# A change to a kernel

A Trainium2 kernel in raw Bass. Each change is traced through the code before it is run; then its result is given, and at the end why.

## The inputs

From the reference program:

~~~python
kernel_name = 'mk_decoder_postln_d2_seqx_r4_2741c6'
~~~

The reference program's inputs, by name, type and shape:

~~~text
x: float32 [2, 1024, 256]
ctx_1024: float32 [2, 77, 256]
L0_attn_q_w1: float32 [256, 1024]
L0_attn_q_b1: float32 [1024]
L0_attn_q_w2: float32 [1024, 256]
L0_attn_q_b2: float32 [256]
L0_attn_k_w1: float32 [256, 1024]
L0_attn_k_b1: float32 [1024]
L0_attn_k_w2: float32 [1024, 256]
L0_attn_k_b2: float32 [256]
L0_attn_v_w1: float32 [256, 1024]
L0_attn_v_b1: float32 [1024]
L0_attn_v_w2: float32 [1024, 256]
L0_attn_v_b2: float32 [256]
L0_attn_proj_w: float32 [256, 256]
L0_attn_proj_b: float32 [256]
L0_xattn_Wq: float32 [1024, 256]
L0_xattn_Wk: float32 [256, 256]
L0_xattn_Wv: float32 [256, 256]
L0_xattn_Wo: float32 [256, 1024]
L0_ffn_gate_w: float32 [8, 256]
L0_ffn_w_gate: float32 [8, 256, 352]
L0_ffn_w_up: float32 [8, 256, 352]
L0_ffn_w_down: float32 [8, 352, 256]
L0_ffn_sw_gate: float32 [256, 704]
L0_ffn_sw_up: float32 [256, 704]
L0_ffn_sw_down: float32 [704, 256]
L1_attn_ln_w: float32 [256]
L1_attn_ln_b: float32 [256]
L1_attn_w_slow: float32 [256, 3088]
L1_attn_w_out: float32 [1024, 256]
L1_xattn_w_concat: float32 [256, 256]
L1_ffn_w1_w: float32 [1024, 256]
L1_ffn_w1_s: float32 [1024]
L1_ffn_w2_w: float32 [1024, 256]
L1_ffn_w2_s: float32 [1024]
L1_ffn_h1_w: float32 [1024, 1024]
L1_ffn_h1_s: float32 [1024]
L1_ffn_h2_w: float32 [1024, 1024]
L1_ffn_h2_s: float32 [1024]
L1_ffn_w3_w: float32 [256, 1024]
L1_ffn_w3_s: float32 [256]
~~~

## The kernel

This version passes the check below. Parts that the changes do not touch are left out, as marked.

~~~python
from contextlib import ExitStack
import concourse.bass as bass
from concourse import mybir
F32 = mybir.dt.float32
F32R = mybir.dt.float32r
ALU = mybir.AluOpType
ACT = mybir.ActivationFunctionType
AX = mybir.AxisListType
P = 128
B, N, D = 2, 1024, 256
T = B * N
NT = T // P
KD = D // P
G = 4
GT = NT // G
GW = T // G
NH = 16
HD = D // NH
HID = 1024
KH = HID // P
S = 77
FL = NH * S
FB = -(-FL // P)
E, F = 8, 352
NE = E + 2
EPS = 1e-5
ds = bass.ds
class Ctx:
    def __init__(self, nc, stack):
        self.nc, self.stack = nc, stack
    def sb(self, name, shape, dt=F32):
        return self.stack.enter_context(self.nc.sbuf_tensor(name, shape, dt))
    def ps(self, name, shape, dt=F32):
        return self.stack.enter_context(self.nc.psum_tensor(name, shape, dt))
    def sems(self, *names):
        return [self.stack.enter_context(self.nc.semaphore(n)) for n in names]
def ring(per_loop, i, j, depth):
    return per_loop * i + max(0, j - depth + 1)
def self_attention_qkv(nc, glob, w, scr):
    with ExitStack() as stack:
# ... lines 41 to 48 left out
        full = c.sb("qkv_full", [P, GW])
# ... lines 50 to 52 left out
        loaded, h_ready, h_done, o_ready, o_done, parts_ready, st0, st1 = c.sems(
            "a_loaded", "a_h_ready", "a_h_done", "a_o_ready", "a_o_done", "a_parts_ready", "a_st0", "a_st1")
        stored = [st0, st1]
        V = glob["V"]
        NLOAD = 16 * 12
        with nc.Block() as block:
            @block.sync
            def _(sp):
# ... lines 61 to 66 left out
                sp.dma_start(b2v[:], w["b2v"].to_broadcast([P, D])).then_inc(loaded, 16)
                sp.dma_start(glob["X"][:], w["x"].rearrange("(t p) d -> p t d", p=P)).then_inc(glob["x_loaded"], 16)
# ... lines 69 to 80 left out
            def _(pe):
                pe.wait_ge(loaded, NLOAD)
                with pe.Fori(0, G) as t:
                    def up(br):
                        for m in range(KH):
                            j = br * KH + m
                            pe.wait_ge(h_done, ring(3 * KH, t, j, 4))
                            for k in range(KD):
                                mm = pe.matmul(hb[:, j % 4], w1[:, br, k, m * P:m * P + P],
                                               xT[:, k, ds(t * GW, GW)], start=k == 0, stop=k == KD - 1)
                            mm.then_inc(h_ready, 1)
                    def down(br):
                        pe.wait_ge(h_done, 3 * KH * t + (br + 1) * KH)
                        for u in range(2 if br < 2 else GT):
                            j = 2 * br + u
                            pe.wait_ge(o_done, ring(8, t, j, 2))
                            for k in range(KH):
                                if br < 2:
                                    mm = pe.matmul(ob[:, j % 2], w2[:, br, k, u * P:u * P + P],
                                                   hid[:, br, k], start=k == 0, stop=k == KH - 1)
                                else:
                                    mm = pe.matmul(ob[:, j % 2, 0:D], hid[:, br, k, u * P:u * P + P],
                                                   w2[:, br, k], start=k == 0, stop=k == KH - 1)
                            mm.then_inc(o_ready, 1)
# ... lines 105 to 111 left out
            def _(act):
                act.wait_ge(loaded, NLOAD)
                with act.Fori(0, G) as t:
                    for j in range(3 * KH):
                        br, m = j // KH, j % KH
                        act.wait_ge(h_ready, 3 * KH * t + j + 1)
                        act.activation(hid[:, br, m], hb[:, j % 4], ACT.Gelu,
                                       bias=b1[:, br, m:m + 1]).then_inc(h_done, 1)
            @block.vector
            def _(dve):
                dve.memset(V[:, :, :, HD:HD + 1], 1.0)
                dve.wait_ge(loaded, NLOAD)
                with dve.Fori(0, G) as t:
                    for j in range(8):
                        if j < 4:
                            br, mt = j // 2, j % 2
                            dve.drain()
                            dve.wait_ge(o_ready, 8 * t + j + 1)
                            dve.tensor_scalar(full[:], ob[:, j % 2], b2[:, br, mt:mt + 1], None,
                                              ALU.add).then_inc(o_done, 1)
                            dve.drain()
                            dve.wait_ge(stored[j % 2], 16 * (2 * t + j // 2))
                            dve.tensor_copy(parts[:, j % 2, 0], full[:])
                            dve.drain()
                            dve.tensor_tensor(parts[:, j % 2, 1], full[:], parts[:, j % 2, 0].bitcast(F32),
# ... lines 137 to 143 stand in the diff
            @block.gpsimd
            def _(pool):
                pool.memset(glob["ident"][:], 0.0)
                pool.drain()
                pool.affine_select(out=glob["ident"][:], in_=glob["ident"][:], compare_op=ALU.not_equal,
                                   fill=1.0, base=0, pattern=[[-1, P]], channel_multiplier=1)
                pool.memset(glob["mhalf"][:], -0.5)
# ... lines 151 to 192 stand in the diff
                sp.wait_ge(const_ready, 1)
                def load(n, p):
                    for part in range(2):
                        for k in (part, part + 2):
                            sp.dma_start(qs[k * HD:(k + 1) * HD, p].bitcast(F32),
                                         scr["qk"][0, part, ds(n * HD, HD), :]).then_inc(ld[p], 16)
                        for k in (2 * part, 2 * part + 1):
                            sp.dma_start(ks[k * HD:(k + 1) * HD, p].bitcast(F32),
                                         scr["qk"][1, part, ds(n * HD, HD), :]).then_inc(ld[p], 16)
                    sp.dma_start(qs[4 * HD:KR, p].bitcast(F32), zero[:].bitcast(F32)).then_inc(ld[p], 16)
                def maxima(n, p):
                    sp.wait_ge(nmp_ready, n + 1)
# ... lines 205 to 357 stand in the diff
        pe.wait_ge(s["tb_done"], ring(per, g, k, 2))
        for st in range(GT):
            t = pe.transpose(tb[:, k, st * P:st * P + P], xs[:, st, k * P:k * P + P], ident[:])
        t.then_inc(s["tb_ready"], 1)
def stage_group(pool, s, g, xs, src, per=2):
    pool.wait_ge(s["tb_ready"], per * g)
    pool.tensor_copy(xs[:], src[:, ds(g * GT, GT), :]).then_inc(s["xs_ready"], 1)
def rstd_group(pool, s, n, mv, rstd, glob, k):
    eps, mhalf = glob["eps"], glob["mhalf"]
    pool.wait_ge(s["mv_ready"], n)
    pool.tensor_tensor(rstd[:], mv[:, :, 1], eps[:].to_broadcast([P, k]), ALU.add)
    pool.drain()
    pool.tensor_tensor(rstd[:], rstd[:], mhalf[:].to_broadcast([P, k]), ALU.pow).then_inc(s["rstd_ready"], 1)
# ... lines 371 to 378 left out
def attention_out(nc, glob, w):
    with ExitStack() as stack:
        c = Ctx(nc, stack)
        xs = c.sb("c_xs", [P, GT, D])
# ... lines 383 to 386 left out
        st6 = c.sb("c_st6", [P, GT, 6])
        mv = c.sb("c_mv", [P, GT, 2])
        rstd = c.sb("c_rstd", [P, GT])
        tb = c.ps("c_tb", [P, 2, 512])
        acc = c.ps("c_acc", [P, 4, 512])
        names = ["loaded", "xs_ready", "tb_ready", "tb_done", "acc_ready", "acc_done", "mv_ready", "rstd_ready"]
        s = dict(zip(names, c.sems(*["c_" + n for n in names])))
        X, ident = glob["X"], glob["ident"]
        with nc.Block() as block:
            @block.sync
            def _(sp):
                sp.dma_start(pw[:], w["proj_w"].rearrange("(k p) n -> p k n", p=P)).then_inc(s["loaded"], 16)
                sp.dma_start(pb[:], w["proj_b"].to_broadcast([P, D])).then_inc(s["loaded"], 16)
# ... lines 400 to 406 stand in the diff
                pe.wait_ge(s["loaded"], 32)
                with pe.Fori(0, G) as g:
                    turn_group(pe, s, g, xs, tb, ident)
                    pe.wait_ge(s["tb_done"], 2 * g + 2)
                    for st in range(GT):
                        pe.wait_ge(s["acc_done"], GT * g)
                        for k in range(KD):
                            mm = pe.matmul(acc[:, st, 0:D], xT[:, k, st * P:st * P + P], pw[:, k],
                                           start=k == 0, stop=k == KD - 1)
                        mm.then_inc(s["acc_ready"], 1)
            @block.scalar
            def _(act):
                with act.Fori(0, G) as g:
                    for k in range(KD):
                        act.wait_ge(s["tb_ready"], KD * g + k + 1)
                        act.copy(xT[:, k], tb[:, k]).then_inc(s["tb_done"], 1)
            @block.vector
            def _(dve):
                dve.wait_ge(s["loaded"], 32)
                with dve.Fori(0, G) as g:
                    dve.drain()
                    for st in range(GT):
                        dve.wait_ge(s["acc_ready"], GT * g + st + 1)
                        dve.tensor_tensor(r[:, st], acc[:, st, 0:D], pb[:], ALU.add).then_inc(s["acc_done"], 1)
                    dve.drain()
                    dve.tensor_tensor(r[:], r[:], X[:, ds(g * GT, GT), :], ALU.add)
                    stats(dve, s, lambda i: r[:, i], st6, mv, GT)
                    dve.wait_ge(s["rstd_ready"], g + 1)
                    for st in range(GT):
                        dve.tensor_scalar(X[:, ds(g * GT + st, 1), :].rearrange("p a d -> p (a d)"), r[:, st],
                                          mv[:, st, 0:1], rstd[:, st:st + 1], ALU.subtract, ALU.mult)
def cross_attention(nc, glob, w, scr, first):
    tag = "e" if first else "h"
    scale = 64.0 ** -0.5 if first else float(HD) ** -0.5
    with ExitStack() as stack:
        c = Ctx(nc, stack)
        keys = c.sb(tag + "_keys", [P, B, KD, FL])
        vals = c.sb(tag + "_vals", [P, B, FB, D])
        X, ident = glob["X"], glob["ident"]
        BS = B * S
        LAST = FL - (FB - 1) * P
        with ExitStack() as inner:
            d = Ctx(nc, inner)
            cT = d.sb(tag + "_cT", [P, KD, BS])
            loaded, kv_ready, kv_done, m_ready, m_done, o_ready, o_done, stored, back, zeroed = d.sems(
                *[tag + "p_" + n for n in ("loaded", "kv_ready", "kv_done", "m_ready", "m_done", "o_ready",
                                           "o_done", "stored", "back", "zeroed")])
            if first:
# ... lines 455 to 459 left out
                vstage = d.sb("e_vstage", [S, B, NH, D])
                kvb = d.ps("e_kvb", [P, 2, 512])
                mb = d.ps("e_mb", [P, 2, 512])
# ... lines 463 to 465 left out
                with nc.Block() as block:
# ... lines 467 to 482 left out
                    def _(pe):
                        pe.wait_ge(loaded, 80)
                        for kv, wt in enumerate((wk, wv)):
                            for mt in range(KD):
                                for k in range(KD):
                                    mm = pe.matmul(kvb[:, kv, mt * BS:(mt + 1) * BS], wt[:, k, mt * P:mt * P + P],
                                                   cT[:, k], start=k == 0, stop=k == KD - 1)
                            mm.then_inc(kv_ready, 1)
                        pe.wait_ge(kv_done, 2)
                        for rt in range(KH):
                            for half in range(2):
# ... lines 494 to 498 left out
                                for k in range(KD):
                                    mm = pe.matmul(mb[:, half, k * BS:(k + 1) * BS], wq[rows, rt, k * P:k * P + P],
                                                   kvT[rows, 0, tile], start=True, stop=True)
                                mm.then_inc(m_ready, 1)
                                if j >= 4:
                                    pe.wait_ge(o_done, j - 3)
                                for b in range(B):
                                    mm = pe.matmul(vb[0:S, 2 * (rt % 2) + half, b * D:(b + 1) * D],
                                                   kvT[rows, 1, tile, b * S:(b + 1) * S], wo[rows, rt],
                                                   start=True, stop=True)
                                mm.then_inc(o_ready, 1)
# ... lines 510 to 524 left out
                    def _(act):
                        for j in range(2 * KH):
                            h = head(j // 2, j % 2)
                            act.wait_ge(o_ready, j + 1)
                            act.copy(vstage[:, :, h], vb[0:S, 2 * (j // 2 % 2) + j % 2]
                                     .rearrange("p (b d) -> p b d", b=B)).then_inc(o_done, 1)
            else:
                wc = d.sb("h_wc", [P, KD, D])
                vb = d.ps("h_vb", [P, 2, 512])
                with nc.Block() as block:
                    @block.sync
                    def _(sp):
                        sp.dma_start(wc[:], w["WcT"].rearrange("(k p) n -> p k n", p=P)).then_inc(loaded, 16)
                        sp.wait_ge(zeroed, 1)
                        for h in range(NH):
                            r0 = (h % 8) * HD
                            sp.dma_start(keys[r0:r0 + HD, :, h // 8, h * S:(h + 1) * S],
                                         w["ctxT"][h * HD:(h + 1) * HD].rearrange("r (b s) -> r b s", b=B))\
                              .then_inc(loaded, 16)
                    @block.vector
                    def _(dve):
                        dve.memset(keys[:], 0.0).then_inc(zeroed, 1)
                        for j in range(B * FB):
                            b, blk = j // FB, j % FB
                            rows = P if blk < FB - 1 else LAST
                            dve.wait_ge(o_ready, j + 1)
                            dve.tensor_copy(vals[0:rows, b, blk], vb[0:rows, j % 2, 0:D]).then_inc(o_done, 1)
                    @block.tensor
                    def _(pe):
                        pe.wait_ge(loaded, 16 * (NH + 1))
                        for j in range(B * FB):
                            b, blk = j // FB, j % FB
                            rows = P if blk < FB - 1 else LAST
                            if j >= 2:
                                pe.wait_ge(o_done, j - 1)
                            for k in range(KD):
                                mm = pe.matmul(vb[0:rows, j % 2, 0:D], keys[:, b, k, blk * P:blk * P + rows],
                                               wc[:, k], start=k == 0, stop=k == KD - 1)
                            mm.then_inc(o_ready, 1)
        xs = c.sb(tag + "_xs", [P, GT, D])
# ... lines 565 to 568 left out
        mx = c.sb(tag + "_mx", [P, 2, NH])
# ... lines 570 to 578 left out
        s = dict(zip(names, c.sems(*[tag + "_" + n for n in names])))
# ... lines 580 to 586 left out
        with nc.Block() as block:
            @block.gpsimd
            def _(pool):
                with pool.Fori(0, G) as g:
                    stage_group(pool, s, g, xs, X, PER)
                    rstd_group(pool, s, g + 1, mv, rstd, glob, GT)
            @block.tensor
            def _(pe):
                with pe.Fori(0, G) as g:
                    b = g // 2
                    def scores(st):
                        pe.wait_ge(s["d_ready"], GT * g + st)
                        for group in products:
                            for i, (a, z, k) in enumerate(group):
                                mm = pe.matmul(sc[:, a:z], xT[:, k, st * P:st * P + P],
# ... lines 602 to 607 left out
                    for st in range(GT):
# ... lines 609 to 621 left out
                        for blk in range(FB):
                            rows = P if blk < FB - 1 else LAST
                            mm = pe.matmul(acc[:, st % 2, 0:D], pT[0:rows, blk],
# ... lines 625 to 694 left out
def mixture_of_experts(nc, glob, w):
    FT = -(-F // P)
    FP = [min(P, F - P * i) for i in range(FT)]
    with ExitStack() as stack:
        c = Ctx(nc, stack)
        xs = c.sb("f_xs", [P, GT, D])
        XT = c.sb("f_XT", [P, KD, T])
# ... lines 702 to 730 left out
        X, ident = glob["X"], glob["ident"]
# ... lines 732 to 735 left out
                def load(e, p):
                    sp.dma_start(wgu[:, p], w["w_gu"][ds(e, 1)].rearrange("a u (k p) f -> p (a u) k f", p=P))\
                      .then_inc(wl[p], 16)
                    sp.dma_start(wd[:, p, 0:FT - 1], w["w_dn"][ds(e, 1), 0:(FT - 1) * P]
                                 .rearrange("a (k p) d -> p (a k) d", p=P)).then_inc(wl[p], 16)
                    sp.dma_start(wd[0:FP[-1], p, FT - 1], w["w_dn"][ds(e, 1), (FT - 1) * P:F]
                                 .rearrange("a p d -> p (a d)")).then_inc(wl[p], 16)
# ... lines 743 to 810 left out
            def _(act):
                with act.Fori(0, G) as g:
                    for k in range(KD):
                        act.wait_ge(s["tb_ready"], KD * g + k + 1)
                        act.copy(XT[:, k, ds(g * GW, GW)], tb[:, k]).then_inc(s["tb_done"], 1)
                    act.wait_ge(s["sub_ready"], 2 * g + 2)
                    act.activation(pe_[:], lg[:], ACT.Exp).then_inc(s["exp_ready"], 1)
                with act.Fori(0, NE) as e:
                    for j in range(HPE):
                        act.wait_ge(s["gu_ready"], HPE * e + j + 1)
                        act.wait_ge(s["h_done"], ring(HPE, e, j, 2))
                        n = FP[j % FT]
                        act.activation(sg[0:n, j % 2], gu[0:n, j % 2, 0], ACT.Silu).then_inc(s["sg_ready"], 1)
# ... lines 824 to 912 left out
def delta_rule(nc, glob, w):
    NP = NT // 2
    KW = HID // NH
    CH = 7
    with ExitStack() as stack:
# ... lines 918 to 947 left out
        X, ident = glob["X"], glob["ident"]
        def heads(a):
            return a.rearrange("p (h d) -> p h d", h=NH)
        with nc.Block() as block:
            @block.sync
            def _(sp):
                for k in range(KD):
                    sp.dma_start(ws[:, k], w["w_slow"][k * P:(k + 1) * P]).then_inc(s["loaded"], 16)
                sp.dma_start(wo[:], w["w_out"].rearrange("(k p) n -> p k n", p=P)).then_inc(s["loaded"], 16)
                sp.dma_start(lnw[:], w["ln_w"].to_broadcast([P, D])).then_inc(s["loaded"], 16)
                sp.dma_start(lnb[:], w["ln_b"].to_broadcast([P, D])).then_inc(s["loaded"], 16)
# ... lines 959 to 1054 left out
            def _(dve):
# ... lines 1056 to 1072 left out
                def positive(p):
                    n = 0
                    for j in range(2 * CH):
                        tm, q = j // CH, j % CH
# ... lines 1077 to 1086 left out
                def coefficients(p):
# ... lines 1088 to 1111 left out
                    dve.wait_ge(s["tb_ready"], 4 * p)
# ... lines 1113 to 1116 left out
                    dve.tensor_tensor(out[:, 1], out[:, 1], prod[:, 0], ALU.add).then_inc(s["o_ready"], 1)
                def residual(p):
                    dve.drain()
                    for tm in range(2):
                        dve.wait_ge(s["acc_ready"], 2 * p + tm + 1)
                        dve.scalar_tensor_tensor(out=r[:, tm], in0=tile(p, tm), scalar=2.0, in1=acc[:, tm, 0:D],
                                                 op0=ALU.mult, op1=ALU.add).then_inc(s["acc_done"], 1)
# ... lines 1124 to 1133 left out
def gated_mlp(nc, glob, w, y):
    with ExitStack() as stack:
        c = Ctx(nc, stack)
        xs = c.sb("i_xs", [P, GT, D])
# ... lines 1138 to 1154 left out
        s = dict(zip(names, c.sems(*["i_" + n for n in names])))
        X, ident = glob["X"], glob["ident"]
        NL = 16 * 7
        with nc.Block() as block:
            @block.sync
            def _(sp):
                for i, name in enumerate(("w1T", "w2T")):
                    sp.dma_start(wab[:, i], w[name].rearrange("(k p) n -> p k n", p=P)).then_inc(s["loaded"], 16)
                for i, name in enumerate(("h1T", "h2T")):
                    sp.dma_start(wh[:, i], w[name].rearrange("(k p) n -> p k n", p=P)).then_inc(s["loaded"], 16)
                sp.dma_start(w3[:], w["w3T"].rearrange("(k p) n -> p k n", p=P)).then_inc(s["loaded"], 16)
                sp.dma_start(sc[:], w["scales"]).then_inc(s["loaded"], 16)
                sp.dma_start(s3[:], w["w3_s"].to_broadcast([P, D])).then_inc(s["loaded"], 16)
                with sp.Fori(0, G) as g:
                    sp.wait_ge(s["y_ready"], g + 1)
                    sp.dma_start(y.rearrange("(t p) d -> p t d", p=P)[:, ds(g * GT, GT), :],
                                 X[:, ds(g * GT, GT), :]).then_inc(s["stored"], 16)
                sp.wait_ge(s["stored"], 16 * G)
            @block.gpsimd
            def _(pool):
                with pool.Fori(0, G) as g:
                    stage_group(pool, s, g, xs, X)
                    rstd_group(pool, s, g + 1, mv, rstd, glob, GT)
            @block.tensor
            def _(pe):
                pe.wait_ge(s["loaded"], NL)
                with pe.Fori(0, G) as g:
                    turn_group(pe, s, g, xs, tb, ident)
                    pe.wait_ge(s["tb_done"], 2 * g + 2)
                    for m in range(KH):
                        pe.wait_ge(s["ab_done"], ring(KH, g, m, 2))
                        for i in range(2):
                            for k in range(KD):
                                mm = pe.matmul(hb[:, 2 * (m % 2) + i], wab[:, i, k, m * P:m * P + P], xT[:, k],
                                               start=k == 0, stop=k == KD - 1)
                        mm.then_inc(s["ab_ready"], 1)
                    for layer in range(2):
# ... lines 1192 to 1195 left out
                        for m in range(KH):
                            pe.wait_ge(s["h_done"], ring(2 * KH, g, KH * layer + m, 4))
                            for k in range(KH):
                                mm = pe.matmul(hb[:, m % 4], wh[:, layer, k, m * P:m * P + P], h[:, layer, k],
                                               start=k == 0, stop=k == KH - 1)
                            mm.then_inc(s["h_ready"], 1)
                    pe.wait_ge(s["h_done"], 2 * KH * (g + 1))
                    for st in range(GT):
                        pe.wait_ge(s["acc_done"], ring(GT, g, st, 2))
                        for k in range(KH):
                            mm = pe.matmul(acc[:, st % 2, 0:D], h[:, 0, k, st * P:st * P + P], w3[:, k],
                                           start=k == 0, stop=k == KH - 1)
                        mm.then_inc(s["acc_ready"], 1)
            @block.scalar
            def _(act):
                act.wait_ge(s["loaded"], NL)
                with act.Fori(0, G) as g:
                    for k in range(KD):
                        act.wait_ge(s["tb_ready"], KD * g + k + 1)
                        act.copy(xT[:, k], tb[:, k]).then_inc(s["tb_done"], 1)
                    for m in range(KH):
                        act.wait_ge(s["ab_ready"], KH * g + m + 1)
                        act.wait_ge(s["ab_done"], ring(KH, g, m, 2))
                        act.activation(sg[:, m % 2], hb[:, 2 * (m % 2)], ACT.Silu, scale=sc[:, 0, m:m + 1])\
                           .then_inc(s["sg_ready"], 1)
                    for layer in range(2):
                        for m in range(KH):
                            act.wait_ge(s["h_ready"], 2 * KH * g + KH * layer + m + 1)
                            act.activation(h[:, 1 - layer, m], hb[:, m % 4], ACT.Gelu,
                                           scale=sc[:, 2 + layer, m:m + 1]).then_inc(s["h_done"], 1)
            @block.vector
            def _(dve):
                dve.wait_ge(s["loaded"], NL)
                with dve.Fori(0, G) as g:
                    for m in range(KH):
                        dve.wait_ge(s["sg_ready"], KH * g + m + 1)
                        dve.scalar_tensor_tensor(out=h[:, 0, m], in0=hb[:, 2 * (m % 2) + 1],
                                                 scalar=sc[:, 1, m:m + 1], in1=sg[:, m % 2], op0=ALU.mult,
                                                 op1=ALU.mult).then_inc(s["ab_done"], 1)
                    dve.drain()
                    for st in range(GT):
                        dve.wait_ge(s["acc_ready"], GT * g + st + 1)
                        dve.tensor_tensor(r[:, st], acc[:, st % 2, 0:D], s3[:], ALU.mult)\
                           .then_inc(s["acc_done"], 1)
                    dve.drain()
                    dve.tensor_tensor(r[:], r[:], X[:, ds(g * GT, GT), :], ALU.add)
                    stats(dve, s, lambda i: r[:, i], st6, mv, GT)
                    dve.wait_ge(s["rstd_ready"], g + 1)
                    for st in range(GT):
                        a = dve.tensor_scalar(X[:, ds(g * GT + st, 1), :].rearrange("p a d -> p (a d)"), r[:, st],
                                              mv[:, st, 0:1], rstd[:, st:st + 1], ALU.subtract, ALU.mult)
                    a.then_inc(s["y_ready"], 1)
def decoder(nc, a, y, scr):
    with ExitStack() as stack:
        c = Ctx(nc, stack)
        glob = {"X": c.sb("X", [P, NT, D]), "ident": c.sb("ident", [P, P]), "mhalf": c.sb("mhalf", [P, 1]),
                "eps": c.sb("eps", [P, 1])}
# ... lines 1253 to 1260 stand in the diff
        cross_attention(nc, glob, a, scr, True)
        mixture_of_experts(nc, glob, a)
        delta_rule(nc, glob, a)
        cross_attention(nc, glob, a, scr, False)
        gated_mlp(nc, glob, a, y)
def layouts(i, np):
    def t(a):
        return np.ascontiguousarray(a.T)
    def cols(v, k):
        return np.ascontiguousarray(v.reshape(k, P).T)
    o = {}
    x = i["x"].reshape(T, D)
    o["x"] = x
    o["xT"] = t(x)
    o["ctxT"] = np.ascontiguousarray(i["ctx_1024"].reshape(B * S, D).T)
# ... lines 1276 to 1284 left out
    o["WqR"] = np.ascontiguousarray(i["L0_xattn_Wq"].reshape(NH, 64, D)[order].reshape(HID, D))
    o["WoR"] = np.ascontiguousarray(i["L0_xattn_Wo"].T.reshape(NH, 64, D)[order].reshape(HID, D))
# ... lines 1287 to 1292 left out
    ws = i["L1_attn_w_slow"].reshape(D, NH, 3 * 64 + 1)
# ... lines 1294 to 1321 left out
~~~

## The check

Each version is built for the chip and then run in the instruction-level simulator with its race detector on. The run must end, and the outputs must be finite and agree with the reference within bounds. A version can fail by a data race, a semaphore race, a deadlock, NaN or inf, wrong values, a read of memory that it has not written, or a refusal by the build. The simulator fills memory that was never written with NaN and refuses most reads of bytes that still belong to an earlier tile. The race detector takes semaphore waits and drains, with what follows from them, as order. Queue order serves between TensorE's matmuls and transposes, except in the row-tile case below; on another engine it does not order a compute instruction's write after an earlier compute instruction's read, whatever the distance. It also counts as data races, when nothing orders them, two engines on one PSUM bank and 32-partition quadrant, reads included; two matmuls from different row tiles of one tiling mode into one bank and quadrant; and two Pool instructions in which different Q7 cores both read or both write the same 16 partitions, the cores being counted from each operand's start partition. A wait on an engine's compute instruction covers its earlier compute instructions. Most reads of SBUF or PSUM bytes last written under another tensor's name are refused, padding included.

## Change 1, to the kernel above

~~~diff
--- before.py
+++ after.py
@@ -137,7 +137,7 @@
                                               ALU.subtract).then_inc(parts_ready, 1)
                         else:
                             dve.wait_ge(o_ready, 8 * t + j + 1)
-                            v = V[:, ds(t * GT + j - 4, 1), :, 0:HD].rearrange("p a h d -> p (a h) d")
+                            v = V[:, ds(t // 2 * NH, NH), ds(t % 2 * GT + j - 4, 1), 0:HD].rearrange("p h a d -> p (h a) d")
                             dve.tensor_tensor(v, ob[:, j % 2, 0:D].rearrange("p (h d) -> p h d", h=NH),
                                               b2v[:].rearrange("p (h d) -> p h d", h=NH),
                                               ALU.add).then_inc(o_done, 1)
@@ -151,42 +151,63 @@
                 pool.memset(glob["eps"][:], EPS)
 def self_attention_heads(nc, glob, scr):
     NQ = N // P
+    VR = 66
+    VC = HD + 1
+    SB = 3
+    LAG = 4
+    LEAD = 8
     KR = 4 * HD + 2
     NLD = 16 * 9
     with ExitStack() as stack:
         c = Ctx(nc, stack)
-        qs = c.sb("at_qs", [KR, 2, N], F32R)
-        ks = c.sb("at_ks", [KR, 2, N], F32R)
+        qs = c.sb("at_qs", [KR, SB, N], F32R)
+        ks = c.sb("at_ks", [KR, SB, N], F32R)
         zero = c.sb("at_zero", [2, N], F32R)
-        vs = c.sb("at_vs", [P, 2, NQ, HD + 1])
-        probs = c.sb("at_probs", [P, 2, NQ, 512])
-        mx = c.sb("at_mx", [P, NQ, 2])
+        vs = c.sb("at_vs", [P, SB, NQ - 1, VR], F32R)
+        vs7 = c.sb("at_vs7", [P, SB, VR])
+        pfull = c.sb("at_pfull", [P, NQ - 1, 512])
+        pfull7 = c.sb("at_pfull7", [P, 2, 512])
+        phi = c.sb("at_phi", [P, 2, NQ - 1, 512], F32R)
+        plo = c.sb("at_plo", [P, 2, NQ - 1, 512], F32R)
+        olo = c.sb("at_olo", [P, NQ, VC])
+        osum = c.sb("at_osum", [P, NQ, VC])
+        mx = c.sb("at_mx", [P, SB, NQ, 2])
         nm = c.sb("at_nm", [P, NQ])
-        nmT = c.sb("at_nmT", [NQ, P])
         nmp = c.sb("at_nmp", [NQ, 2, P], F32R)
-        outT = c.sb("at_outT", [P, 512])
-        rc = c.sb("at_rc", [P, 4])
-        s1 = c.ps("at_s1", [P, 2, 512])
+        outT = c.sb("at_outT", [2 * VC, 2, 512])
+        rc = c.sb("at_rc", [P, NQ, 1])
+        s1 = c.ps("at_s1", [P, SB, 512])
         s2 = c.ps("at_s2", [P, 2, 512])
         pv = c.ps("at_pv", [P, 2, 512])
-        tm = c.ps("at_tm", [P, 512])
-        to = c.ps("at_to", [P, 512])
-        (ld0, ld1, mrow0, mrow1, s1_ready, s1_done, s2_ready, p_ready, v_ready, pv_ready, out_ready, to_ready,
-         to_done, nm_ready, tm_ready, nmp_ready, const_ready) = c.sems(
-            "b_ld0", "b_ld1", "b_mrow0", "b_mrow1", "b_s1_ready", "b_s1_done", "b_s2_ready", "b_p_ready",
+        turned = c.ps("at_turned", [P, 512])
+        ld = c.sems(*[f"b_ld{i}" for i in range(SB)])
+        mrow = c.sems(*[f"b_mrow{i}" for i in range(SB)])
+        (s1_ready, s1_done, s2_ready, p_ready, v_ready, pv_ready, out_ready, to_ready,
+         to_done, nm_ready, tm_ready, nmp_ready, const_ready, lo_pool, lo_dve) = c.sems(
+            "b_s1_ready", "b_s1_done", "b_s2_ready", "b_p_ready",
             "b_v_ready", "b_pv_ready", "b_out_ready", "b_to_ready", "b_to_done", "b_nm_ready", "b_tm_ready",
-            "b_nmp_ready", "b_const_ready")
-        ld, mrow = [ld0, ld1], [mrow0, mrow1]
+            "b_nmp_ready", "b_const_ready", "b_lo_pool", "b_lo_dve")
         V, ATT, ident = glob["V"], glob["ATT"], glob["ident"]
         NB = B * NH
+        to = turned[:, 0:NQ * 2 * VC].rearrange("p (k c) -> p k c", c=2 * VC)
+        tm = turned[0:NQ, NQ * 2 * VC:NQ * 2 * VC + P]
         def heads(eng, one):
-            one(0, 0, True, False)
-            one(1, 1, True, True)
-            with eng.Fori(1, NB // 2 - 1) as i:
-                one(2 * i, 0, True, True)
-                one(2 * i + 1, 1, True, True)
-            one(NB - 2, 0, True, True)
-            one(NB - 1, 1, False, True)
+            one((0, 0, 0))
+            with eng.Fori(0, (NB - 3) // SB) as i:
+                for k in range(1, SB + 1):
+                    one((SB * i + k, k % SB, i + k // SB))
+            for n in range(1 + (NB - 3) // SB * SB, NB):
+                one((n, n % SB, n // SB))
+        def after(h, d):
+            n, q, r = h
+            if isinstance(n, int) and n + d >= NB:
+                return None
+            return n + d, (q + d) % SB, r + (q + d) // SB
+        def first(h):
+            return isinstance(h[0], int) and h[0] == 0
+        def row_at(h, s):
+            a = after(h, 1 + (s + LEAD) // 16)
+            return (a, (s + LEAD) % 16) if a else None
         with nc.Block() as block:
             @block.sync
             def _(sp):
@@ -205,153 +226,212 @@
                     for part in range(2):
                         sp.dma_start(qs[4 * HD + part:4 * HD + part + 1, p].bitcast(F32)
                                      .rearrange("a (q r) -> a q r", r=P), nmp[:, part, :].bitcast(F32)).then_inc(mrow[p], 16)
-                load(0, 0)
-                load(1, 1)
+                def one(n, q):
+                    maxima(n + 1, (q + 1) % SB)
+                    sp.wait_ge(s2_ready, 16 * (n + 1))
+                    load(n + SB, q)
+                for n in range(SB):
+                    load(n, n)
                 maxima(0, 0)
-                with sp.Fori(0, NB // 2 - 1) as i:
-                    for p in range(2):
-                        n = 2 * i + p
-                        maxima(n + 1, 1 - p)
-                        sp.wait_ge(s2_ready, 16 * (n + 1))
-                        load(n + 2, p)
-                maxima(NB - 1, 1)
+                with sp.Fori(0, (NB - SB) // SB) as i:
+                    for q in range(SB):
+                        one(SB * i + q, q)
+                for n in range((NB - SB) // SB * SB, NB - SB):
+                    one(n, n % SB)
+                for n in range(NB - SB, NB - 1):
+                    maxima(n + 1, (n + 1) % SB)
             @block.tensor
             def _(pe):
                 pe.wait_ge(const_ready, 1)
-                def score_rows(n, p, u):
-                    qt, kh = u // 2, u % 2
+                def score_rows(h, u):
+                    n, q, r = h
+                    qt, kh, bank = u // 2, u % 2, (q + u) % SB
                     if u == 0:
-                        pe.wait_ge(ld[p], NLD * (n // 2 + 1))
-                    if isinstance(n, int) and n == 0:
-                        if u >= 2:
-                            pe.wait_ge(s1_done, u - 1)
-                    else:
-                        pe.wait_ge(s1_done, 16 * n + u - 1)
-                    pe.matmul(s1[:, u % 2], qs[:, p, qt * P:qt * P + P], ks[:, p, kh * 512:kh * 512 + 512],
+                        pe.wait_ge(ld[q], NLD * (r + 1))
+                    if not first(h):
+                        pe.wait_ge(s1_done, 16 * n + u - SB + 1)
+                    elif u >= SB:
+                        pe.wait_ge(s1_done, u - SB + 1)
+                    pe.matmul(s1[:, bank], qs[:, q, qt * P:qt * P + P], ks[:, q, kh * 512:kh * 512 + 512],
                               start=True, stop=True).then_inc(s1_ready, 1)
-                def turn_maxima(n):
-                    pe.wait_ge(nm_ready, n + 1)
-                    pe.transpose(tm[0:NQ, 0:P], nm[:], ident[:]).then_inc(tm_ready, 1)
-                def turn_out(n, qh):
-                    pe.wait_ge(out_ready, 2 * n + qh + 1)
-                    pe.wait_ge(to_done, 2 * n + qh)
-                    for st in range(4):
-                        t = pe.transpose(to[:, st * P:st * P + P], outT[:, st * P:st * P + P], ident[:])
+                def score_cols(h, s):
+                    n, q, r = h
+                    qh, kt = s // NQ, s % NQ
+                    if s == 0:
+                        pe.wait_ge(mrow[q], 32 * (r + 1))
+                    if not first(h):
+                        pe.wait_ge(p_ready, 16 * n + s - 1)
+                    elif s >= 2:
+                        pe.wait_ge(p_ready, s - 1)
+                    pe.matmul(s2[:, s % 2], ks[:, q, kt * P:kt * P + P], qs[:, q, qh * 512:qh * 512 + 512],
+                              start=True, stop=True).then_inc(s2_ready, 1)
+                def turn_maxima(h):
+                    pe.wait_ge(nm_ready, h[0] + 1)
+                    pe.transpose(tm, nm[:], ident[:]).then_inc(tm_ready, 1)
+                def turn_out(n):
+                    pe.wait_ge(out_ready, 2 * n + 2)
+                    if not isinstance(n, int) or n:
+                        pe.wait_ge(to_done, n)
+                    for k in range(NQ):
+                        t = pe.transpose(to[:, k], outT[:, k // 4, k % 4 * P:k % 4 * P + P],
+                                         ident[0:2 * VC, 0:2 * VC])
                     t.then_inc(to_ready, 1)
-                def values(n, p, s):
+                def values(h, s):
+                    n, q, r = h
                     qh, kt = s // NQ, s % NQ
                     pe.wait_ge(p_ready, 16 * n + s + 1)
                     if s == 0:
                         pe.wait_ge(v_ready, n + 1)
-                    if kt == 0:
-                        pe.wait_ge(out_ready, 2 * n)
-                    mm = pe.matmul(pv[0:HD + 1, qh], vs[:, p, kt], probs[:, qh, kt], start=kt == 0,
-                                   stop=kt == NQ - 1)
+                    if kt == 0 and not (first(h) and qh == 0):
+                        pe.wait_ge(out_ready, 2 * n + qh - 1)
                     if kt == NQ - 1:
-                        mm.then_inc(pv_ready, 1)
-                def one(n, p, nxt, prev):
+                        pe.matmul(pv[0:VR, qh], vs7[:, q], pfull7[:, qh], start=False, stop=True)\
+                          .then_inc(pv_ready, 1)
+                    else:
+                        pe.matmul(pv[0:VR, qh], vs[:, q, kt], phi[:, qh, kt], start=kt == 0, stop=False)
+                        if kt == 0:
+                            pe.wait_ge(lo_dve, 2 * n + qh + 1)
+                        else:
+                            pe.wait_ge(lo_pool, 6 + 12 * n + 6 * qh + kt)
+                        pe.matmul(pv[0:VR, qh], vs[:, q, kt], plo[:, qh, kt], start=False, stop=False)
+                def one(h):
+                    following = after(h, 1)
+                    for s in range(LAG, 16 + LAG):
+                        if s < 16:
+                            score_cols(h, s)
+                        elif following:
+                            score_cols(following, s - 16)
+                        row = row_at(h, s)
+                        if row:
+                            score_rows(*row)
+                        if s == 18 - LEAD and following:
+                            turn_maxima(following)
+                        values(h, s - LAG)
+                        if s == 7 and not first(h):
+                            turn_out(h[0] - 1)
+                for u in range(16):
+                    score_rows((0, 0, 0), u)
+                turn_maxima((0, 0, 0))
+                for u in range(LAG + LEAD):
+                    score_rows((1, 1, 0), u)
+                for u in range(LAG):
+                    score_cols((0, 0, 0), u)
+                heads(pe, one)
+                turn_out(NB - 1)
+            @block.scalar
+            def _(act):
+                act.preload_act_table(ACT.Exp)
+                with act.Fori(0, NB) as n:
                     for s in range(16):
                         qh, kt = s // NQ, s % NQ
-                        if s == 0:
-                            pe.wait_ge(mrow[p], 32 * (n // 2 + 1))
-                        pe.wait_ge(p_ready, ring(16, n, s, 2))
-                        pe.matmul(s2[:, s % 2], ks[:, p, kt * P:kt * P + P], qs[:, p, qh * 512:qh * 512 + 512],
-                                  start=True, stop=True).then_inc(s2_ready, 1)
-                        if nxt and 4 <= s < 12:
-                            score_rows(n + 1, 1 - p, 2 * (s - 4))
-                            score_rows(n + 1, 1 - p, 2 * (s - 4) + 1)
-                        if s >= 2:
-                            values(n, p, s - 2)
-                        if s == 3 and prev:
-                            turn_out(n - 1, 1)
-                        if s == 12:
-                            turn_out(n, 0)
-                        if s == 13 and nxt:
-                            turn_maxima(n + 1)
-                    values(n, p, 14)
-                    values(n, p, 15)
-                for u in range(16):
-                    score_rows(0, 0, u)
-                turn_maxima(0)
-                heads(pe, one)
-                turn_out(NB - 1, 1)
-            @block.scalar
-            def _(act):
-                with act.Fori(0, NB) as n:
-                    act.wait_ge(pv_ready, 2 * n)
-                    for s in range(16):
+                        full = pfull7[:, qh] if kt == NQ - 1 else pfull[:, kt]
+                        if kt == 0:
+                            act.wait_ge(pv_ready, 2 * n + qh)
+                            act.wait_ge(lo_dve, 2 * n + qh)
+                        elif kt < NQ - 1:
+                            act.wait_ge(lo_pool, 12 * n + 6 * qh + kt)
                         act.wait_ge(s2_ready, 16 * n + s + 1)
-                        act.activation(probs[:, s // NQ, s % NQ], s2[:, s % 2], ACT.Exp,
-                                       scale=float(HD) ** -0.5).then_inc(p_ready, 1)
+                        a = act.activation(full, s2[:, s % 2], ACT.Exp, scale=float(HD) ** -0.5)
+                        if kt < NQ - 1:
+                            a = act.activation(phi[:, qh, kt], s2[:, s % 2], ACT.Exp, scale=float(HD) ** -0.5)
+                        a.then_inc(p_ready, 1)
             @block.vector
             def _(dve):
                 dve.memset(zero[:].bitcast(mybir.dt.uint32), 0)
                 dve.memset(ks[4 * HD:KR].bitcast(F32), 1.0)
-                dve.memset(outT[:], 0.0)
+                dve.memset(vs[:].bitcast(F32), 0.0)
                 dve.drain()
-                dve.memset(rc[:], 0.0).then_inc(const_ready, 1)
-                def row_max(n, u):
+                dve.memset(vs7[:], 0.0).then_inc(const_ready, 1)
+                def row_max(h, u):
+                    n, q, r = h
                     dve.wait_ge(s1_ready, 16 * n + u + 1)
-                    dve.reduce_max(mx[:, u // 2, u % 2:u % 2 + 1], s1[:, u % 2], AX.X).then_inc(s1_done, 1)
-                def head_max(n):
-                    dve.drain()
-                    dve.tensor_reduce(nm[:], mx[:], AX.X, ALU.max, negate=True).then_inc(nm_ready, 1)
-                def split_max(n, p):
-                    dve.drain()
+                    dve.reduce_max(mx[:, q, u // 2, u % 2:u % 2 + 1], s1[:, (q + u) % SB], AX.X)\
+                       .then_inc(s1_done, 1)
+                def head_max(h):
+                    dve.drain()
+                    dve.tensor_reduce(nm[:], mx[:, h[1]], AX.X, ALU.max, negate=True).then_inc(nm_ready, 1)
+                def split_max(h):
+                    n, q, r = h
                     dve.wait_ge(tm_ready, n + 1)
-                    dve.wait_ge(mrow[1 - p], 32 * ((n + p) // 2))
-                    dve.tensor_copy(nmT[:], tm[0:NQ, 0:P])
-                    dve.drain()
-                    dve.tensor_copy(nmp[:, 0], nmT[:])
-                    dve.drain()
-                    dve.tensor_tensor(nmp[:, 1], nmT[:], nmp[:, 0].bitcast(F32), ALU.subtract)\
+                    if not first(h):
+                        dve.wait_ge(mrow[(q - 1) % SB], 32 * (r + (1 if q else 0)))
+                    dve.tensor_copy(nmp[:, 0], tm)
+                    dve.drain()
+                    dve.tensor_tensor(nmp[:, 1], tm, nmp[:, 0].bitcast(F32), ALU.subtract)\
                        .then_inc(nmp_ready, 1)
                 def copy_out(n, qh):
-                    dve.drain()
-                    dve.wait_ge(pv_ready, 2 * n + qh + 1)
-                    dve.tensor_copy(outT[0:HD + 1], pv[0:HD + 1, qh]).then_inc(out_ready, 1)
-                def normalise(n, qh):
-                    dve.wait_ge(to_ready, 2 * n + qh + 1)
-                    o = to[:].rearrange("p (s d) -> p s d", d=P)
-                    dve.reciprocal(rc[:].rearrange("p (s d) -> p s d", d=1), o[:, :, HD:HD + 1])
-                    dve.drain()
-                    dve.tensor_tensor(ATT[:, ds((n // NH) * NQ + qh * 4, 4), ds((n % NH) * HD, HD)],
-                                      o[:, :, 0:HD], rc[:].rearrange("p (s d) -> p s d", d=1)
-                                      .to_broadcast([P, 4, HD]), ALU.mult).then_inc(to_done, 1)
-                def one(n, p, nxt, prev):
-                    if prev:
-                        copy_out(n - 1, 1)
-                        normalise(n - 1, 1)
-                    if nxt:
-                        for u in range(12):
-                            row_max(n + 1, u)
-                    copy_out(n, 0)
-                    if nxt:
-                        for u in range(12, 16):
-                            row_max(n + 1, u)
-                        head_max(n + 1)
-                    normalise(n, 0)
-                    if nxt:
-                        split_max(n + 1, 1 - p)
+                    if not isinstance(n, int) or n:
+                        dve.wait_ge(to_ready, n)
+                    dve.wait_ge(pv_ready, 2 * n + qh + 2)
+                    dve.tensor_copy(outT[:, qh], pv[0:2 * VC, qh]).then_inc(out_ready, 1)
+                def normalise(n):
+                    dve.wait_ge(to_ready, n + 1)
+                    dve.tensor_copy(olo[:], to[:, :, VC:2 * VC])
+                    dve.drain()
+                    dve.tensor_tensor(osum[:], to[:, :, 0:VC], olo[:], ALU.add).then_inc(to_done, 1)
+                    dve.drain()
+                    dve.reciprocal(rc[:], osum[:, :, HD:VC])
+                    dve.drain()
+                    dve.tensor_tensor(ATT[:, ds(n, 1)].rearrange("p a k d -> p (a k) d"),
+                                      osum[:, :, 0:HD], rc[:].to_broadcast([P, NQ, HD]), ALU.mult)
+                def low_part(h, qh):
+                    dve.wait_ge(p_ready, 16 * h[0] + NQ * qh + 1)
+                    dve.tensor_tensor(plo[:, qh, 0], pfull[:, 0], phi[:, qh, 0].bitcast(F32), ALU.subtract)\
+                       .then_inc(lo_dve, 1)
+                def take_v(h):
+                    n, q, r = h
+                    if not (isinstance(n, int) and n < SB):
+                        dve.wait_ge(pv_ready, 2 * (n - SB) + 3)
+                    v = V[:, ds(n, 1)].rearrange("p a k d -> p (a k) d")
+                    dve.tensor_copy(vs[:, q, :, 0:VC], v[:, 0:NQ - 1])
+                    dve.tensor_copy(vs7[:, q, 0:VC], v[:, NQ - 1])
+                    dve.drain()
+                    dve.tensor_tensor(vs[:, q, :, VC:2 * VC], v[:, 0:NQ - 1],
+                                      vs[:, q, :, 0:VC].bitcast(F32), ALU.subtract).then_inc(v_ready, 1)
+                def one(h):
+                    following = after(h, 1)
+                    for s in range(LAG, 16 + LAG):
+                        if s == 5 and not first(h):
+                            copy_out(h[0] - 1, 1)
+                        if s == 9 and not first(h):
+                            normalise(h[0] - 1)
+                        if s == 10:
+                            low_part(h, 1)
+                        if s == 13:
+                            copy_out(h[0], 0)
+                        if following:
+                            if s == 16 - LEAD:
+                                head_max(following)
+                            if s == 19 - LEAD:
+                                split_max(following)
+                            if s == 15:
+                                take_v(following)
+                            if s == 18:
+                                low_part(following, 0)
+                        row = row_at(h, s)
+                        if row:
+                            row_max(*row)
                 for u in range(16):
-                    row_max(0, u)
-                head_max(0)
-                split_max(0, 0)
+                    row_max((0, 0, 0), u)
+                head_max((0, 0, 0))
+                take_v((0, 0, 0))
+                split_max((0, 0, 0))
+                for u in range(LAG + LEAD):
+                    row_max((1, 1, 0), u)
+                low_part((0, 0, 0), 0)
                 heads(dve, one)
                 copy_out(NB - 1, 1)
-                normalise(NB - 1, 1)
+                normalise(NB - 1)
             @block.gpsimd
             def _(pool):
-                def take(n, p):
-                    pool.tensor_copy(vs[:, p].rearrange("p k d -> p k d"),
-                                     V[:, ds((n // NH) * NQ, NQ), ds(n % NH, 1), :]
-                                     .rearrange("p k a d -> p k (a d)")).then_inc(v_ready, 1)
-                take(0, 0)
-                take(1, 1)
-                with pool.Fori(1, NB // 2) as i:
-                    for p in range(2):
-                        pool.wait_ge(pv_ready, 4 * i + 2 * p - 2)
-                        take(2 * i + p, p)
+                pool.sem_inc(lo_pool, 6)
+                pool.sem_inc(pv_ready, 1)
+                with pool.Fori(0, NB) as n:
+                    for qh in range(2):
+                        for kt in range(1, NQ - 1):
+                            pool.wait_ge(p_ready, 16 * n + NQ * qh + kt + 1)
+                            pool.tensor_tensor(plo[:, qh, kt], pfull[:, kt], phi[:, qh, kt].bitcast(F32),
+                                               ALU.subtract).then_inc(lo_pool, 1)
 def turn_group(pe, s, g, xs, tb, ident, used=0, per=2):
     pe.wait_ge(s["xs_ready"], g + 1)
     for k in range(KD):
@@ -400,7 +480,12 @@
             @block.gpsimd
             def _(pool):
                 with pool.Fori(0, G) as g:
-                    stage_group(pool, s, g, xs, glob["ATT"])
+                    pool.wait_ge(s["tb_ready"], KD * g)
+                    for st in range(GT):
+                        a = pool.tensor_copy(xs[:, st].rearrange("p (h d) -> p h d", d=HD),
+                                             glob["ATT"][:, ds(g // 2 * NH, NH), ds(g % 2 * GT + st, 1)]
+                                             .rearrange("p h a d -> p (h a) d"))
+                    a.then_inc(s["xs_ready"], 1)
                     rstd_group(pool, s, g + 1, mv, rstd, glob, GT)
             @block.tensor
             def _(pe):
@@ -1253,8 +1338,8 @@
         glob["x_loaded"], = c.sems("x_loaded")
         with ExitStack() as att:
             ca = Ctx(nc, att)
-            glob["ATT"] = ca.sb("ATT", [P, NT, D])
-            glob["V"] = ca.sb("V", [P, NT, NH, HD + 1])
+            glob["ATT"] = ca.sb("ATT", [P, B * NH, N // P, HD])
+            glob["V"] = ca.sb("V", [P, B * NH, N // P, HD + 1])
             self_attention_qkv(nc, glob, a, scr)
             self_attention_heads(nc, glob, scr)
             attention_out(nc, glob, a)
~~~

### Trace

**Step 1. Hunks in order.**
- QKV: the `v` view of `V` goes from tile-major to head-major, `ds(t // 2 * NH, NH)`, tile `t % 2 * GT + j - 4`.
- Heads, allocation: `qs`, `ks`, `vs`, `mx` get SB=3 slots. New `vs7`, `pfull`, `pfull7`, `phi`, `plo`, `olo`, `osum`. PSUM is `s1` (3 banks), `s2` (2), `pv` (2) and `turned` (1). `to` and `tm` become views of `turned`. New semaphores `lo_pool`, `lo_dve`, three `ld`, three `mrow`.
- Heads, streams: SP, PE, ACT, DVE and Pool bodies are rewritten with LAG=4, LEAD=8.
- `attention_out`: Pool stages `xs` from head-major `ATT`, one copy per tile.
- `decoder`: `ATT` and `V` get new shapes.

**Step 2. Layout of V and ATT.** For t=0, j=4 the write covers heads 0..15, tile 0. For t=3, j=7, `3 // 2 * 16` = 16 and `3 % 2 * 4 + 3` = 7, so heads 16..31, tile 7. `take_v` reads `V[:, ds(n, 1)]` with n = b*16+h, which matches. The last column is set by `dve.memset(V[:, :, :, HD:HD + 1], 1.0)`. `attention_out` reads with the same index formula.

**Step 3. Space.** PSUM is 3+2+2+1 = 8 banks, exactly the whole. `to` takes 8*34 = 272 columns and `tm` columns 272..399, so both lie within the 512 of one bank. SBUF in this phase: `qs`, `ks` 24 KiB, `zero` 4, `vs` and `vs7` about 6.2, `pfull` and `pfull7` 18, `phi` and `plo` 56, `outT` 4, plus X, V and ATT about 49. That is well below the limit.

**Step 4. Does the pv_ready preset make a semaphore race?** `pool.sem_inc(pv_ready, 1)` precedes PE's own increments. PE's first comes at `values((0,0,0), 7)`, after `pe.wait_ge(lo_pool, 6 + 12 * n + 6 * qh + kt)` with at least 7. That value needs a Pool subtraction issued after both `sem_inc` lines. So the increments are chained, and ACT's wait for 1 is met by the preset.

**Step 5. phi, plo, pfull reuse.** At kt=0 ACT waits `pv_ready` ≥ 2n+qh, which with the preset means 2n+qh-1 real completions: head n-1 with the same qh is finished, so `phi[:, qh]` is free. For n=2, qh=0 that is 3 real completions, and (1,0) is the third. Pool and DVE write `plo[:, qh]` only after `p_ready` from that ACT stretch. `pfull[:, kt]` is guarded by `lo_pool` ≥ 12n+6qh+kt; for n=0, qh=0, kt=6 the preset 6 satisfies it, and for qh=1, kt=1 it asks 7, the first Pool result. `pfull[:, 0]` uses `lo_dve`. These close.

**Step 6. pv and outT.** `copy_out(n-1, qh)` brings `out_ready` to 2n+qh-1, exactly PE's wait before overwriting `pv[:, qh]`. `copy_out(n, ...)` waits `to_ready` ≥ n, so `turn_out(n-1)` has read `outT`. It reads 34 rows of the 66 written. The zero columns of `vs` and `vs7` come from the memsets.

**Step 7. s1 ring.** Head h, item u uses bank (q+u)%3. As 16 ≡ 1 mod 3, the bank sequence continues across heads. The wait `16 * n + u - SB + 1` leaves three in flight. This closes too.

**Step 8. The shared bank `turned`: is every PE write ordered against every DVE read?** Three pairs arise.

First, `turn_out(n-1)` against the earlier `split_max` reading `tm`: PE waits `out_ready` ≥ 2n, raised by `copy_out(n-1, 1)` at DVE s=5, after the previous body's `split_max` at s=11. Ordered.

Second, `turn_out` against the previous `normalise`: `pe.wait_ge(to_done, n)` covers both reads of `to`, since `to_done` is on the second.

Third, `turn_maxima` against `normalise`. On DVE, in the body of head n=1:
- s=7: `row_max(2, 15)`.
- s=8 = 16 - LEAD: `head_max(2)` raises `nm_ready` to 3; then `row_max(3, 0)`.
- s=9: `normalise(0)`: `dve.wait_ge(to_ready, 1)`, then `dve.tensor_copy(olo[:], to[:, :, VC:2 * VC])` and the add that reads `to[:, :, 0:VC]`.
- s=11: `split_max(2)`.

On PE, the same body:
- s=7: `turn_out(0)` raises `to_ready` to 1.
- s=10 = 18 - LEAD: `turn_maxima(2)`: `pe.wait_ge(nm_ready, h[0] + 1)` = 3, then `pe.transpose(tm, nm[:], ident[:])`.

`nm_ready` = 3 comes from s=8 on DVE, before `normalise(0)` at s=9. A wait on a compute instruction covers its engine's earlier compute instructions, not later ones.

**Step 9. Does anything else PE waited on include normalise(0)?** Between its s=7 and the transpose at s=10, PE waits on:
- `score_cols((1,1,0), 8..10)`: `p_ready` up to 16+9 = 25. ACT's item 8 of head 1 waits `lo_dve` ≥ 3, which is `low_part(1, 0)`, done at s=18 of the previous body. `low_part(1, 1)` comes at s=10, after normalise, but only makes 4.
- `score_rows` for head 3, u=0,1,2: `s1_done` ≥ 48+u-2 = 46, 47, 48. The 48th is `row_max(2, 15)`, at DVE s=7.
- `values(1, 4..6)`: `p_ready` and `lo_pool`; Pool waits only on `p_ready`. None is at kt=0, so no `out_ready` wait falls here.
- `to_done` is asked for next in `turn_out(1)`, in the following body.

None reaches s=9 on DVE. From the other side, `normalise(0)` waits on `to_ready` only, raised before the transpose, so it is not ordered after the transpose either.

**Step 10. Do the two collide?** `tm` is partitions 0..7, columns 272..399; `to` is all partitions, columns 0..271. The bytes are disjoint, but bank and quadrant 0 are the same. The Trainium skill's PSUM page states that two engines on one bank and quadrant at once collide even at disjoint columns. The pair stands unordered on every body with `following` and a preceding head, n=1 to n=30. With n=0, `normalise` is skipped.

**Step 11. Remaining places.** `nm` is rewritten only after DVE's `tm_ready` wait. `nmp` is guarded by the previous slot's `mrow`. `split_max` reads `tm` after `tm_ready`, and no PE write to `turned` follows until `out_ready`. `take_v` has its drain before the subtraction. No cycle of waits shows: PE's s=10 needs DVE's s=8, and DVE's s=9 needs PE's s=7. The definitions behind `preload_act_table` and `sem_inc` are not printed.

**Step 12. Weighing.** The values should come out right, and no refusal shows in the printed lines. The one fault is `turn_maxima` writing the `turned` bank while `normalise` may be reading it, first met in head 1's body. A detector that takes only semaphores and drains as order should report it on any schedule. The forecast is a data race on a PSUM bank.

Verdict before the run: it fails with a data race (chance of passing: 8 in 100).

### Result

The version failed with a data race.

~~~text
PsumBankConflict: PSUM bank conflict (core 0): PE WRITE(at_turned) and the earlier DVE READ(at_turned) both use PSUM bank 7, partitions 0-31, and nothing orders them: the earlier instruction is DVE instruction #137 and engine PE is only synchronized with DVE instructions through #135.
Prior Instruction I-2543 : DVE TensorCopy wait:S[b_to_ready]>=R[DVE_tmp_2540] out=[dt.float32@at_olo_set:[[136, 128], [1, 136]]] in=[dt.float32@at_turned_set+17:[[512, 128], [34, 8], [1, 17]]] 
Current Instruction I-1150 :  PE Matmult wait:S[b_nm_ready]>=R[PE_tmp_1115] out=[dt.float32@at_turned_set+272:[[512, 8], [1, 128]]] in=[dt.float32@ident_set:[[128, 128], [1, 128]], dt.float32@at_nm_set:[[8, 128], [1, 8]]] start_tensor_calc=True stop_tensor_calc=True is_transpose=True tile_size=(128, 32) tile_position=(0, 0)  update:S[b_tm_ready]++1
~~~

## Trying a fix

Step 8 found this in its third pair, and step 9 ruled out cover by other waits. PE's I-1150 writes columns 272 on, waiting only on `b_nm_ready`; DVE's I-2543, #137, is the `olo` copy in `normalise`. PE's order reaches #135 only. `turn_maxima` must wait on `to_done`, raised by the last `to` read.

~~~diff
--- before.py
+++ after.py
@@ -268,4 +268,6 @@
                 def turn_maxima(h):
                     pe.wait_ge(nm_ready, h[0] + 1)
+                    if not isinstance(h[0], int) or h[0] > 1:
+                        pe.wait_ge(to_done, h[0] - 1)
                     pe.transpose(tm, nm[:], ident[:]).then_inc(tm_ready, 1)
                 def turn_out(n):
~~~

In body n the transpose for head n+1 now waits for `to_done` of n, which `normalise(n-1)` raises after both reads of `to`. That needs `to_ready` of n, from PE's s=7, and DVE's s=8, fed by PE's s=8; so no cycle forms at s=10. The calls for heads 0 and 1 have no earlier `normalise` and skip the wait. The remaining risk is a fault later than head 1, which the stopped run never reached. Chance of passing: 83 in 100.

The patched version passed the check.

The run confirms that the unordered pair is gone and that no other fault shows through the last head; the patched version was not run on a chip. The patch cures the fault: `to_done` sits on the `osum` add, the last read of `to`, so the wait asks no later DVE work. It gives up the overlap of the `tm` transpose with those two reads. No other printed place needs the same mend.

## Why change 1 failed

The rule comes from the check: two engines on one PSUM bank and quadrant need an order, reads included. Before change 1, `to` and `tm` were two tensors of a bank each, so these accesses could overlap freely.

A chip is exposed too, if the accesses overlap (not run): the PSUM page reports a TensorE write with a VectorE read in one bank and quadrant as `PSUM_COLLISION`, with mostly wrong data for the reader.

The trace in hindsight. Steps 8 to 10 decided it.

Four slips leave the finding intact. Step 9 lists "`values(1, 4..6)`" between s=7 and the transpose; `turn_maxima` is issued before `values` at s=10, so only items 4 and 5 fall there. Step 11 says "no PE write to `turned` follows until `out_ready`"; after `split_max((0, 0, 0))` the next such write is `turn_maxima` of head 1, and PE has not yet waited on `out_ready` at all (its first such wait, for 0, is in `values` at s=12). `nm_ready` 2, from a `head_max` after that `split_max`, orders it. Step 8's "Three pairs arise" leaves out this fourth pair, `turn_maxima` against an earlier `split_max`; `nm_ready` orders it for every head after head 0. Step 9's list also leaves out `pe.wait_ge(ld[q], NLD * (r + 1))` at u=0 of head 3; on DVE it reaches only `nmp_ready` 2, through SP's `maxima` before that load, which is earlier too.

The patched version, otherwise unchanged, supports the other closures as far as the check goes. Step 11 left the unprinted `preload_act_table` and `sem_inc` open; no build refusal occurred.

To carry over. When two PSUM tensors are merged into views of one bank, check every access through one view against every other engine's access through the other in the same 32-partition quadrant, reads against reads included, and test whether the increment that a wait counts is raised by the earlier access or after it, or already before it.
